# A change to a kernel

A Trainium2 kernel in raw Bass. Each change is traced through the code before it is run; then its result is given, and at the end why.

## The inputs

From the reference program:

~~~python
kernel_name = 'mk_decoder_preln_d2_seqx_r8_d2a8e2'
~~~

The reference program's inputs, by name, type and shape:

~~~text
x: float32 [16, 128, 128]
ctx_512: float32 [16, 120, 64]
L0_attn_W_in: float32 [128, 512]
L0_attn_W_delta: float32 [256, 256]
L0_attn_b_delta: float32 [256]
L0_attn_W_B: float32 [256, 16]
L0_attn_W_C: float32 [256, 16]
L0_attn_A_log: float32 [256, 16]
L0_attn_D_param: float32 [256]
L0_attn_W_out: float32 [256, 128]
L0_xattn_Wq: float32 [128, 128]
L0_xattn_bq: float32 [128]
L0_xattn_Wk: float32 [64, 128]
L0_xattn_bk: float32 [128]
L0_xattn_Wv: float32 [64, 128]
L0_xattn_bv: float32 [128]
L0_ffn_w_router: float32 [128, 8]
L0_ffn_w1: float32 [8, 128, 256]
L0_ffn_w3: float32 [8, 128, 256]
L0_ffn_w2: float32 [8, 256, 128]
L0_ffn_sw1: float32 [128, 256]
L0_ffn_sw3: float32 [128, 256]
L0_ffn_sw2: float32 [256, 128]
L1_attn_omega: float32 [1, 1, 256]
L1_attn_Win: float32 [512, 128]
L1_attn_Wl: float32 [256, 256]
L1_attn_bl: float32 [256]
L1_attn_Wv: float32 [256, 256]
L1_attn_bv: float32 [256]
L1_attn_Wout: float32 [128, 256]
L1_xattn_Wq: float32 [128, 128]
L1_xattn_bq: float32 [128]
L1_xattn_Wk: float32 [64, 128]
L1_xattn_bk: float32 [128]
L1_xattn_Wv: float32 [64, 128]
L1_xattn_bv: float32 [128]
L1_xattn_Wo: float32 [128, 128]
L1_xattn_bo: float32 [128]
L1_ffn_gate_wi: float32 [128, 512]
L1_ffn_gate_bi: float32 [512]
L1_ffn_gate_wo: float32 [512, 128]
L1_ffn_gate_bo: float32 [128]
L1_ffn_exp_wi: float32 [8, 128, 512]
L1_ffn_exp_bi: float32 [8, 512]
L1_ffn_exp_wo: float32 [8, 512, 128]
L1_ffn_exp_bo: float32 [8, 128]
~~~

## The kernel

This version passes the check below. Parts that the changes do not touch are left out, as marked.

~~~python
import numpy as np
import concourse.bass as bass
from concourse import mybir
from contextlib import ExitStack
F32 = mybir.dt.float32
BF16 = mybir.dt.bfloat16
F32R = mybir.dt.float32r
ALU = mybir.AluOpType
ACT = mybir.ActivationFunctionType
AX = mybir.AxisListType
P = 128
B, T, D = 16, 128, 128
N = B * T
GB = 4
NG = B // GB
GT = GB * T
DI = 256
HI = DI // P
NS = 16
LK, DC = 120, 64
E = 8
H0 = 256
# ... lines 23 to 25 left out
NH, DK = 16, 8
HQ = 4
EPS = 1e-5
SELU_L = 1.0507009873554805
SELU_A = 1.6732632423543772
SELU_LA = SELU_L * SELU_A
NLN = 6
EB = 8
UR = 8
def decoder_program(nc, a, out):
    with ExitStack() as ctx:
        def sb(name, shape, dt=F32):
            return ctx.enter_context(nc.sbuf_tensor(name, shape, dt))
        def sem(name):
            return ctx.enter_context(nc.semaphore(name))
        ps = ctx.enter_context(nc.psum_tensor("ps", [P, 8, GT], F32))
        X = sb("X", [P, B, D])
        LN = sb("LN", [P, 2, N])
        xn = LN[:, 0, :].rearrange("p (b d) -> p b d", b=B)
        xnT = LN[:, 1, :]
        stats = sb("stats", [P, B, 6])
        mv = sb("mv", [P, B, 2])
        rstd = sb("rstd", [P, B])
        mhalf = sb("mhalf", [P, B])
        ident = sb("ident", [P, P])
        ones = sb("ones", [P, P])
        sel = sb("sel", [3 * 32, 32, P], BF16)
        bc3 = sb("bc3", [3 * 32, N], BF16)
        hmask = sb("hmask", [P, HQ])
        tri = sb("tri", [P, E, E])
# ... lines 56 to 84 left out
        with nc.sbuf_tensor("R", [P, 4, 2, 2 * GT], F32) as R:
            pass
        sb("over_R0", [P, 2, 2 * GT])
        xhl = sb("xhl", [P, 2, N], F32R)
        whl = sb("whl", [P, 2, 2, GT], F32R)
        with nc.sbuf_tensor("G", [P, 6, HI, N], F32) as G:
# ... lines 91 to 93 left out
        kz = sb("kz", [P, 2, 2, HQ * LK], F32R)
        ew1 = R[:, 0, :, :].rearrange("p s (w n) -> p s w n", w=2)
        S = {}
        for name in (
            "x_in0", "x_in1", "x_in2", "x_in3", "w_mamba", "w_ctx", "w_lru", "w_att", "w_gate", "w_e0a", "w_e0b", "w_e1a", "w_e1b", "out_sent",
            "const", "const_rest", "dve_step", "act_step", "pool_step",
            "ln_stats", "ln_xn", "ln_tr", "ln_xnT", "ln_lo", "w_upper", "w_split",
            "in_mm", "in_silu", "dl_mm", "dl_abs", "dl_exp", "dl_relu", "dl_ln", "dl_done", "bc_mm", "bc_split",
            "diag_ready", "b_bcast", "c_bcast", "decay_0", "decay", "b_copied", "drive", "scanned", "hc", "y_acc", "y_gated", "a_out", "a_res",
            "q_mm", "q_ev", "k_mm", "k_ev", "v_mm", "v_ev", "sc_mm", "sc_max", "sc_exp", "pt_mm", "pt_ev", "pv_mm", "pv_res",
            "rt_mm", "rt_sub", "rt_exp", "rt_cw", "up_mm", "silu0", "hid0", "down0", "res0",
            "xz_mm", "xz_ev", "l_mm", "l_ev", "v2_mm", "v2_ev", "lam_done", "z_silu", "sq_done", "vv_mm", "vv_read", "nb_done",
            "w_done", "dots_in", "vl_done", "r_dot", "r_s", "r_r", "r_acc", "r_g", "r_h", "r_lm", "g1_ready", "d_out", "d_res",
# ... lines 107 to 113 left out
            def __init__(self, eng, s):
                self.eng, self.s, self.n = eng, s, 0
            def __call__(self, ins):
                self.n += 1
                ins.then_inc(self.s, 1)
                self.eng.wait_ge(self.s, self.n)
        block = ctx.enter_context(nc.Block())
        SPLIT = (0, 2, 3, 5)
        PARTS = ((0, 0), (0, 1), (1, 0))
        ln_bank = lambda i, g: g + 4 * (i == 5)
        wslot = lambda n: (n + 1) % 2
        N_E0, N_WIN1, N_GATE, N_E1 = 1, E + 2, E + 3, E + 4
        gcols = lambda g: slice(g * GT, (g + 1) * GT)
        gb = lambda g: slice(g * GB, (g + 1) * GB)
        GBUF = lambda i: G[:, i, :, :]
# ... lines 129 to 162 left out
        def bank(i, n=1):
            return ps[:, i:i + n, :]
        @block.sync
        def _(sp):
            for g in range(NG):
                sp.dma_start(X[:, gb(g), :], a["x"].rearrange("b t d -> t b d")[:, gb(g), :]).then_inc(S[f"x_in{g}"], 16)
            half = lambda ap: ap.rearrange("(k p) n -> p k n", p=P)
            row = lambda ap: ap.rearrange("(o n) -> o n", o=1)
            tiles = lambda ap: ap.rearrange("p (m n) -> p m n", n=P)
            def load(s, pairs):
                for name, src in pairs:
                    sp.dma_start(w[name][:], src).then_inc(S[s], 16)
            load("w_mamba", (("W_in", tiles(a["W_in"])), ("W_delta", half(a["W_delta"])), ("b_delta", a["b_delta"]),
                             ("W_BC", half(a["W_BC"])), ("A_log", half(a["A_log"])), ("D_param", a["D_param"]),
                             ("W_out", half(a["W_out"])), ("omega", a["omega"])))
            load("w_ctx", (("ctxT", a["ctxT"]), ("Wq0", a["Wq0"]), ("bq0", a["bq0"]), ("Wk0", a["Wk0"]),
                           ("Wv0", a["Wv0"]), ("router0", a["router0"])))
            load("w_lru", (("Win1", tiles(a["Win1"])), ("Wl", half(a["Wl"])), ("bl", a["bl"]),
                           ("Wv", half(a["Wv"])), ("bv", a["bv"]), ("Wout1", half(a["Wout1"]))))
            load("w_att", (("Wq1", a["Wq1"]), ("bq1", a["bq1"]), ("Wk1", a["Wk1"]), ("Wv1", a["Wv1"]),
                           ("Wo1", a["Wo1"]), ("bo1", row(a["bo1"]))))
            load("w_gate", (("gate_wi", tiles(a["gate_wi"])), ("gate_bi", a["gate_bi"]),
                            ("gate_wo", half(a["gate_wo"])), ("gate_bo", row(a["gate_bo"])),
                            ("exp_bi", a["exp_bi"]), ("exp_bo", a["exp_bo"])))
            def expert0(slot, s, w1, w3, w2):
                sp.dma_start(ew0[:, slot, 0, :], w1).then_inc(S[s], 16)
                sp.dma_start(ew0[:, slot, 1, :], w3).then_inc(S[s], 16)
                sp.dma_start(ew0[:, slot, 2, :].rearrange("p (m n) -> p m n", m=M0), half(w2)).then_inc(S[s], 16)
            expert0(0, "w_e0a", a["w1"][0], a["w3"][0], a["w2"][0])
            expert0(1, "w_e0b", a["w1"][1], a["w3"][1], a["w2"][1])
            for e in range(2, E + 1):
                sp.wait_ge(S["down0"], NG * (e - 1))
                if e < E:
                    expert0(e % 2, "w_e0b" if e % 2 else "w_e0a", a["w1"][e], a["w3"][e], a["w2"][e])
                else:
                    expert0(0, "w_e0a", a["sw1"], a["sw3"], a["sw2"])
            def expert1(slot, s, e):
                sp.dma_start(ew1[:, slot, 0, :], a["exp_wi"][e]).then_inc(S[s], 16)
                sp.dma_start(ew1[:, slot, 1, :].rearrange("p (m n) -> p m n", m=M1), half(a["exp_wo"][e])).then_inc(S[s], 16)
            sp.wait_ge(S["y_gated"], NG)
            for e in range(E):
                if e >= 2:
                    sp.wait_ge(S["down1"], NG * (e - 1))
                expert1(e % 2, "w_e1b" if e % 2 else "w_e1a", e)
            for g in range(NG):
                sp.wait_ge(S["res1"], NG * (E - 1) + g + 1)
                sp.dma_start(out.rearrange("b t d -> t b d")[:, gb(g), :], X[:, gb(g), :]).then_inc(S["out_sent"], 16)
            sp.wait_ge(S["out_sent"], 16 * NG)
        @block.gpsimd
        def _(pool):
            step = Chain(pool, S["pool_step"])
            gp = nc.gpsimd
            def normalize(i, groups=range(NG)):
                for g in groups:
                    pool.wait_ge(S["ln_stats"], i * NG + g + 1)
                    if i >= 1:
                        pool.wait_ge(S["ln_tr"], (i - 1) * NG + g + 1)
                    step(gp.tensor_tensor(rstd[:, gb(g)], small[:, 0, gb(g)], mhalf[:, gb(g)], ALU.pow))
                    for b in range(g * GB, (g + 1) * GB):
                        ins = gp.tensor_scalar(xn[:, b, :], X[:, b, :], mv[:, b, 0:1], rstd[:, b:b + 1], ALU.subtract, ALU.mult)
                    ins.then_inc(S["ln_xn"], 1)
            def split(n, src):
                step(gp.tensor_copy(whl[:, wslot(n), 0], src))
                gp.tensor_tensor(whl[:, wslot(n), 1], src, whl[:, wslot(n), 0].bitcast(F32), ALU.subtract).then_inc(S["w_split"], 1)
            step(gp.memset(mhalf[:], -0.5))
            step(gp.memset(ident[:], 0.0))
            gp.affine_select(out=ident[:], in_=ident[:], compare_op=ALU.not_equal, fill=1.0, base=0,
                             pattern=[[-1, P]], channel_multiplier=1).then_inc(S["const"], 1)
            normalize(0)
            gp.memset(ones[:], 1.0)
            step(gp.memset(sel[:], 0.0))
            for k in range(3):
                part = sel[32 * k:32 * k + 32, :, :]
                step(gp.affine_select(out=part, in_=part, compare_op=ALU.not_equal, fill=1.0, base=0,
                                      pattern=[[-1, 32], [0, P]], channel_multiplier=1))
# ... lines 238 to 242 left out
            for r in range(P // 32):
# ... lines 244 to 246 left out
                step(gp.affine_select(out=part, in_=part, compare_op=ALU.is_ge, fill=0.0, base=DK - 1,
                                      pattern=[[DK, HQ]], channel_multiplier=-1))
            gp.memset(cw1[:], 0.0).then_inc(S["const_rest"], 1)
            for g in range(NG):
                pool.wait_ge(S["dl_done"], 2 * g + 2)
                for n in range(NS):
                    i, j = g * NS + n, n % 2
                    pool.wait_ge(S["b_copied"], i + 1)
                    if i >= 2:
                        pool.wait_ge(S["scanned"], i - 1)
                    gp.tensor_tensor(
                        dBu[:, j, :].rearrange("p (h n) -> p h n", h=HI), duT[:, :, gcols(g)],
                        Bsb[:, j:j + 1, :].broadcast_to([P, HI, GT]), ALU.mult).then_inc(S["drive"], 1)
            step(gp.memset(nones[:], -1.0))
            normalize(1)
            def split_e0(e):
                pool.wait_ge(S["w_e0b" if e % 2 else "w_e0a"], 48 * (e // 2 + 1))
                if e >= 2:
                    pool.wait_ge(S["up_mm"], M0 * NG * (e - 1))
                split(N_E0 + e, ew0[:, e % 2, 0:2].rearrange("p w n -> p (w n)"))
            split_e0(0)
            split_e0(1)
            normalize(2)
            for e in range(2, E + 1):
                split_e0(e)
            pool.wait_ge(S["w_lru"], 16 * 6)
            pool.wait_ge(S["up_mm"], M0 * NG * E)
            split(N_WIN1, w["Win1"][:].rearrange("p m n -> p (m n)"))
            normalize(3)
            tok = lambda buf, g: buf[:, :, gcols(g)].rearrange("p h (b t) -> p h b t", b=GB)
            for g in range(NG):
                for buf, src, ready in ((vb, nb, "vv_read"), (vw, ww, "w_done")):
                    pool.wait_ge(S[ready], g + 1)
                    if buf is vb:
                        pool.wait_ge(S["nb_done"], g + 1)
                    gp.memset(tok(buf, g)[:, :, :, 0:1], 0.0)
                    gp.tensor_tensor(tok(buf, g)[:, :, :, 1:T], tok(vv, g)[:, :, :, 1:T], tok(src, g)[:, :, :, 0:T - 1],
                                     ALU.mult).then_inc(S["dots_in"], 1)
            at = lambda buf, t: buf.rearrange("p h (b t) -> p h b t", b=B)[:, :, :, bass.ds(t, 1)].rearrange("p h b o -> p h (b o)")
            def add_drive(t, k):
                pool.wait_ge(S["r_lm"], t)
                gp.tensor_tensor(grec[:, k % 2], lm[:, (k - 1) % 2, 0], at(nb, t), ALU.subtract).then_inc(S["r_g"], 1)
            with pool.Fori(0, T - 2 * UR + 1, UR) as t0:
                for k in range(1, UR + 1):
                    add_drive(t0 + k, k)
            for t in range(T - UR + 1, T):
                add_drive(t, t % UR)
            pool.wait_ge(S["hk_ev"], NG)
            step(gp.tensor_copy(khl[:, 0].bitcast(F32R), k1T))
            gp.tensor_tensor(khl[:, 1].bitcast(F32R), k1T, khl[:, 0], ALU.subtract).then_inc(S["hk_split"], 1)
            pool.wait_ge(S["d_out"], NG)
            step(gp.memset(vz, 0.0))
            normalize(4)
            def keys(b):
                if b >= 2:
                    pool.wait_ge(S["hs_mm"], 2 * (b - 1))
                for i in range(2):
                    ins = gp.tensor_tensor(kz[:, b % 2, i, :].rearrange("p (j k) -> p j k", j=HQ),
                                           khl[:, i, b, :].unsqueeze(1).broadcast_to([P, HQ, LK]),
                                           hmask[:].unsqueeze(2).broadcast_to([P, HQ, LK]), ALU.mult)
                ins.then_inc(S["kz_ready"], 1)
            pool.wait_ge(S["hk_split"], 1)
            keys(0)
            pool.wait_ge(S["bo_ev"], 1)
            pool.wait_ge(S["ln_xn"], 5 * NG)
            gp.tensor_tensor(X[:], X[:], bo_b.unsqueeze(1).broadcast_to([P, B, D]), ALU.add).then_inc(S["bo_add"], 1)
            for b in range(B):
                if b + 1 < B:
                    keys(b + 1)
                if b >= 2:
                    pool.wait_ge(S["ho_mm"], b - 1)
                for j in range(HQ):
                    ins = gp.tensor_copy(vz[0:LK, b % 2, j].rearrange("p (r i d) -> p r i d", r=4, i=HQ)[:, :, j, :],
                                         v1S[0:LK, b, :].rearrange("p (r i d) -> p r i d", r=4, i=HQ)[:, :, j, :])
                ins.then_inc(S["vz_ready"], 1)
                for q in range(2):
                    hh = slice(8 * q, 8 * q + 8)
                    pool.wait_ge(S["hs_inv"], 2 * b + q + 1)
                    if b:
                        pool.wait_ge(S["ht_mm"], 2 * b - 1 + q)
                    if q == 0 and b % GB == GB - 2 and b > GB:
                        normalize(5, (b // GB - 1,))
                    gp.tensor_tensor(n1[:, hh, :], e1[:, hh, :], small[:, 3, hh].unsqueeze(2).broadcast_to([P, 8, LK]), ALU.mult)\
                        .then_inc(S["hs_norm"], 1)
            pool.wait_ge(S["w_gate"], 16 * 6)
            split(N_GATE, w["gate_wi"][:].rearrange("p m n -> p (m n)"))
            def split_e1(e):
                pool.wait_ge(S["w_e1b" if e % 2 else "w_e1a"], 32 * (e // 2 + 1))
                if e >= 2:
                    pool.wait_ge(S["up1_mm"], M1 * NG * (e - 1))
                elif e == 1:
                    pool.wait_ge(S["gu_mm"], M1 * NG)
                split(N_E1 + e, ew1[:, e % 2, 0])
            normalize(5, (NG - 1,))
            for e in range(E):
                split_e1(e)
        @block.scalar
        def _(act):
            sc = nc.scalar
            step = Chain(act, S["act_step"])
            def xnT_copy(i, groups=range(NG)):
                for g in groups:
                    act.wait_ge(S["ln_tr"], i * NG + g + 1)
                    src = bank(ln_bank(i, g))[:, 0, :]
                    if i == 2:
                        sc.copy(xnT[:, gcols(g)], src)
                    sc.copy((xhl[:, 0] if i in SPLIT else xnT)[:, gcols(g)], src).then_inc(S["ln_xnT"], 1)
            act.wait_ge(S["w_mamba"], 16 * 8)
            sc.copy(whl[:, wslot(0), 0], w["W_in"][:].rearrange("p m n -> p (m n)")).then_inc(S["w_upper"], 1)
            step(sc.activation(negA[:].rearrange("p h n -> p (h n)"), w["A_log"][:].rearrange("p h n -> p (h n)"), ACT.Exp))
            step(sc.mul(negA[:].rearrange("p h n -> p (h n)"), negA[:].rearrange("p h n -> p (h n)"), -1.0))
            step(sc.activation(coef[:, 1, :], w["omega"][:], ACT.Abs))
            step(sc.activation(coef[:, 1, :], coef[:, 1, :], ACT.Exp, scale=-1.0))
            sc.activation(coef[:, 1, :], coef[:, 1, :], ACT.Ln, bias=1.0).then_inc(S["omega_ln"], 1)
            xnT_copy(0, (0,))
            for g in range(NG):
                if g + 1 < NG:
                    xnT_copy(0, (g + 1,))
                for m in range(4):
                    act.wait_ge(S["in_mm"], 4 * g + m + 1)
                    dst = uT if m < HI else zT
                    sc.activation(dst[:, m % HI, gcols(g)], bank(4 + m)[:, 0, :], ACT.Silu).then_inc(S["in_silu"], 1)
            for g in range(NG):
                for m in range(HI):
                    act.wait_ge(S["dl_mm"], HI * g + m + 1)
                    sc.activation(tmpT[:, m, gcols(g)], bank(2 * (g % 2) + m)[:, 0, :], ACT.Abs,
                                  bias=w["b_delta"][:, m:m + 1]).then_inc(S["dl_abs"], 1)
                act.wait_ge(S["dl_abs"], HI * (g + 1))
                sc.activation(tmpT[:, :, gcols(g)], tmpT[:, :, gcols(g)], ACT.Exp, scale=-1.0).then_inc(S["dl_exp"], 1)
            for g in range(NG):
                act.wait_ge(S["dl_exp"], g + 1)
                sc.activation(tmpT[:, :, gcols(g)], tmpT[:, :, gcols(g)], ACT.Ln, bias=1.0).then_inc(S["dl_ln"], 1)
            def b_copy(i):
                act.wait_ge(S["b_bcast"], i + 1)
                if i >= 2:
                    act.wait_ge(S["drive"], i - 1)
                sc.copy(Bsb[:, i % 2, :], bank(4)[:, 0, :]).then_inc(S["b_copied"], 1)
            b_copy(0)
            for g in range(NG):
                act.wait_ge(S["dl_done"], 2 * g + 1)
                for n in range(NS):
# ... lines 388 to 392 left out
                    for m in range(HI):
                        sc.activation(
                            bank(2 * j + m)[:, 0, :].rearrange("p (b t) -> p b t", b=GB)[:, :, 1:T],
                            dT[:, m, gcols(g)].rearrange("p (b t) -> p b t", b=GB)[:, :, 1:T], ACT.Exp,
                            scale=negA[:, m, n:n + 1]).then_inc(S["decay"], 1)
            act.wait_ge(S["y_gated"], NG)
            for g in range(NG):
                act.wait_ge(S["k_mm"], g + 1)
                sc.copy(kT[:, gb(g), :], bank(4 + g)[:, 0, 0:GB * LK].rearrange("p (b k) -> p b k", b=GB)).then_inc(S["k_ev"], 1)
            for g in range(NG):
                act.wait_ge(S["v_mm"], g + 1)
                sc.copy(vS[0:LK, gb(g), :], bank(4 + g)[0:LK, 0, :].rearrange("p (b d) -> p b d", b=GB)).then_inc(S["v_ev"], 1)
            xnT_copy(1)
            for g in range(NG):
                act.wait_ge(S["q_mm"], g + 1)
                sc.activation(qT[:, gcols(g)], bank(4 + g)[:, 0, :], ACT.Identity, bias=w["bq0"][:, 0:1]).then_inc(S["q_ev"], 1)
            for g in range(NG):
                act.wait_ge(S["sc_max"], g + 1)
                for b in range(GB):
                    sc.activation(pr[:, g * GB + b, :], bank(g)[:, 0, b * LK:(b + 1) * LK], ACT.Exp,
                                  bias=small[:, 1, g * GB + b:g * GB + b + 1],
                                  accum_out=small[:, 2, g * GB + b:g * GB + b + 1]).then_inc(S["sc_exp"], 1)
            xnT_copy(2)
            for i in range((E + 1) * NG):
                for m in range(M0):
                    k = M0 * i + m
                    act.wait_ge(S["up_mm"], k + 1)
                    if i >= 2:
                        act.wait_ge(S["hid0"], k + 1 - 2 * M0)
                    sc.activation(sh[:, i % 2, m * GT:(m + 1) * GT], bank(m)[:, 0, :], ACT.Silu).then_inc(S["silu0"], 1)
                if i == 0:
                    act.wait_ge(S["rt_sub"], 1)
                    sc.activation(router[:, 1, :, :], router[:, 0, :, :], ACT.Exp).then_inc(S["rt_exp"], 1)
            xnT_copy(3)
            act.wait_ge(S["coef_done"], 1)
            def xz_copy(g):
                for m in range(4):
                    act.wait_ge(S["xz_mm"], 4 * g + m + 1)
                    sc.copy((xi if m < HI else z1)[:, m % HI, gcols(g)], bank(4 + m)[:, 0, :]).then_inc(S["xz_ev"], 1)
            xz_copy(0)
            for g in range(NG):
# ... lines 434 to 445 left out
            for g in range(NG):
                act.wait_ge(S["hk_mm"], g + 1)
                sc.copy(k1T[:, gb(g), :], bank(4 + g)[:, 0, 0:GB * LK].rearrange("p (b k) -> p b k", b=GB)).then_inc(S["hk_ev"], 1)
            for g in range(NG):
                act.wait_ge(S["hv_mm"], g + 1)
                act.wait_ge(S["g1_ready"], NG)
                sc.copy(v1S[0:LK, gb(g), :], bank(4 + g)[0:LK, 0, :].rearrange("p (b d) -> p b d", b=GB)).then_inc(S["hv_ev"], 1)
            act.wait_ge(S["bo_mm"], 1)
            sc.copy(bo_b, bank(4)[:, 0, 0:P]).then_inc(S["bo_ev"], 1)
            xnT_copy(4)
            for g in range(NG):
                act.wait_ge(S["hq_mm"], g + 1)
                sc.activation(qhl[:, 0, gcols(g)], bank(4 + g)[:, 0, :], ACT.Identity, bias=w["bq1"][:, 0:1]).then_inc(S["hq_ev"], 1)
            def head_out_copy(b):
                act.wait_ge(S["ho_mm"], b + 1)
                if b:
                    act.wait_ge(S["hw_mm"], b)
                for r in range(4):
                    rows = slice(32 * r, 32 * r + 32)
                    ins = sc.copy(oT[rows, :], bank(6)[rows, 0, r * T:(r + 1) * T])
                ins.then_inc(S["ho_ev"], 1)
            for b in range(-1, B):
                if b >= 1:
                    head_out_copy(b - 1)
                for q in range(2):
# ... lines 471 to 476 left out
                    if b + 1 < B:
                        c = b + 1
                        act.wait_ge(S["hs_sub"], 2 * c + q + 1)
                        if c:
                            act.wait_ge(S["hs_norm"], 2 * c - 1 + q)
                        sc.activation(e1[:, 8 * q:8 * q + 8, :], p1[:, 8 * q:8 * q + 8, :], ACT.Exp,
                                      scale=float(DK) ** -0.5).then_inc(S["hs_exp"], 1)
            head_out_copy(B - 1)
            xnT_copy(5)
            def selu(i, slot, banks, lin_bias, exp_bias, mm_s, act_s):
                for m in range(M1):
                    act.wait_ge(S[mm_s], M1 * i + m + 1)
                    sc.activation(G[:, 0, slot, m * GT:(m + 1) * GT], banks[:, m, :], ACT.Exp, bias=exp_bias[m])
                    sc.activation(G[:, 1, slot, m * GT:(m + 1) * GT], banks[:, m, :], ACT.Relu, bias=lin_bias[m],
                                  scale=SELU_L).then_inc(S[act_s], 1)
            act.wait_ge(S["coef_sp"], 1)
            for g in range(NG):
# ... lines 494 to 505 left out
        def _(dve):
            v = nc.vector
            step = Chain(dve, S["dve_step"])
            def ln_stats(i, g):
                bs = range(g * GB, (g + 1) * GB)
                for b in bs:
                    ins = v.bn_stats(stats[:, b, :], X[:, b, :])
                step(ins)
                for b in bs:
                    ins = v.bn_aggr(mv[:, b, :], stats[:, b, :])
                step(ins)
                v.tensor_scalar(small[:, 0, gb(g)], mv[:, gb(g), 1], EPS, None, ALU.add).then_inc(S["ln_stats"], 1)
            def ln_lower(i, g):
                dve.wait_ge(S["ln_xnT"], i * NG + g + 1)
                v.tensor_tensor(xhl[:, 1, gcols(g)], bank(ln_bank(i, g))[:, 0, :], xhl[:, 0, gcols(g)].bitcast(F32),
                                ALU.subtract).then_inc(S["ln_lo"], 1)
            def layer_norm(i, complete):
                for g in range(NG + 2):
                    if g < NG:
                        complete(g)
                        ln_stats(i, g)
                    if g >= 2 and i in SPLIT:
                        ln_lower(i, g - 2)
# ... lines 529 to 542 left out
            def x_ready(g):
                dve.wait_ge(S[f"x_in{g}"], 16)
                if g == NG - 1:
                    dve.wait_ge(S["w_upper"], 1)
                    v.tensor_tensor(whl[:, wslot(0), 1], w["W_in"][:].rearrange("p m n -> p (m n)"),
                                    whl[:, wslot(0), 0].bitcast(F32), ALU.subtract).then_inc(S["w_split"], 1)
            layer_norm(0, x_ready)
            dve.wait_ge(S["w_mamba"], 16 * 8)
            dve.wait_ge(S["const"], 1)
            for m in range(HI):
                v.tensor_scalar(diagD[:, m, :], ident[:], w["D_param"][:, m:m + 1], None, ALU.mult).then_inc(S["diag_ready"], 1)
            step(v.tensor_scalar(coef[:, 0, :], w["omega"][:], 0.0, None, ALU.max))
            dve.wait_ge(S["omega_ln"], 1)
            step(v.tensor_tensor(coef[:, 3, :], coef[:, 0, :], coef[:, 1, :], ALU.add))
            v.tensor_scalar(coef[:, 2, :], coef[:, 3, :], -8.0, None, ALU.mult).then_inc(S["coef_done"], 1)
            def bc_split(g):
                dve.wait_ge(S["bc_mm"], g + 1)
                psBC = bank(4 + g)[0:2 * NS, 0, :]
                rem = yT[0:2 * NS, 0, gcols(g)]
                mid = yT[0:2 * NS, 1, gcols(g)].bitcast(BF16)[:, 0:GT]
                step(v.tensor_copy(bc3[0:32, gcols(g)], psBC))
                step(v.tensor_tensor(rem, psBC, bc3[0:32, gcols(g)], ALU.subtract))
                step(v.tensor_copy(mid, rem))
                v.tensor_copy(bc3[32:64, gcols(g)], mid)
                v.tensor_tensor(bc3[64:96, gcols(g)], rem, mid, ALU.subtract).then_inc(S["bc_split"], 1)
            def relu_delta(g):
                for m in range(HI):
                    dve.wait_ge(S["dl_abs"], HI * g + m + 1)
                    v.tensor_scalar(dT[:, m, gcols(g)], bank(2 * (g % 2) + m)[:, 0, :], w["b_delta"][:, m:m + 1], 0.0,
                                    ALU.add, ALU.max).then_inc(S["dl_relu"], 1)
            def delta_and_drive(g):
                dve.wait_ge(S["dl_ln"], g + 1)
                dve.wait_ge(S["dl_relu"], HI * (g + 1))
                v.tensor_tensor(dT[:, :, gcols(g)], dT[:, :, gcols(g)], tmpT[:, :, gcols(g)], ALU.add).then_inc(S["dl_done"], 1)
                dve.wait_ge(S["dl_done"], 2 * g + 1)
                v.tensor_tensor(duT[:, :, gcols(g)], dT[:, :, gcols(g)], uT[:, :, gcols(g)], ALU.mult).then_inc(S["dl_done"], 1)
# ... lines 579 to 607 left out
            def add_out(done, res):
                def complete(g):
                    dve.wait_ge(S[done], g + 1)
                    v.tensor_tensor(X[:, gb(g), :], X[:, gb(g), :], bank(g)[:, 0, :].rearrange("p (b d) -> p b d", b=GB),
                                    ALU.add).then_inc(S[res], 1)
                    dve.wait_ge(S[res], g + 1)
                return complete
# ... lines 615 to 622 left out
            def add_attended(g):
                dve.wait_ge(S["sc_exp"], GB * (g + 1))
                step(v.reciprocal(small[:, 3, gb(g)], small[:, 2, gb(g)]))
                dve.wait_ge(S["pv_mm"], g + 1)
                for b in range(GB):
                    bi = g * GB + b
                    v.scalar_tensor_tensor(X[:, bi, :], bank(g)[:, 0, b * D:(b + 1) * D], small[:, 3, bi:bi + 1], X[:, bi, :],
                                           ALU.mult, ALU.add).then_inc(S["pv_res"], 1)
                dve.wait_ge(S["pv_res"], GB * (g + 1))
            layer_norm(2, add_attended)
            def choose_experts():
                dve.wait_ge(S["rt_mm"], 1)
                lg = bank(7)[:, 0, 0:B * E].rearrange("p (b e) -> p b e", b=B)
                step(v.tensor_reduce(small[:, 1, :], lg, AX.X, ALU.max))
                v.tensor_tensor(router[:, 0], lg, small[:, 1, :].unsqueeze(2).broadcast_to([P, B, E]), ALU.subtract)\
                    .then_inc(S["rt_sub"], 1)
                dve.wait_ge(S["rt_exp"], 1)
                choose(router[:, 1], cw0[:, :, 0:E]).then_inc(S["rt_cw"], 1)
                dve.wait_ge(S["rt_cw"], 1)
            def add_expert(i, cw, e, dn, rs):
                g = i % NG
                dve.wait_ge(S[dn], i + 1)
                for b in range(GB):
                    bi = g * GB + b
                    ins = v.scalar_tensor_tensor(X[:, bi, :], bank(4 + i % 2)[:, 0, b * D:(b + 1) * D], cw[:, bi, e:e + 1],
                                                 X[:, bi, :], ALU.mult, ALU.add)
                ins.then_inc(S[rs], 1)
# ... lines 650 to 670 left out
            def v_and_square(g):
                for m in range(HI):
                    dve.wait_ge(S["v2_mm"], HI * g + m + 1)
                    v.tensor_scalar(vv[:, m, gcols(g)], bank(2 - 2 * m)[:, 0, :], w["bv"][:, m:m + 1], None, ALU.add)\
                        .then_inc(S["v2_ev"], 1)
                dve.wait_ge(S["v2_ev"], HI * (g + 1))
                v.tensor_tensor(sq[:, :, gcols(g)], vv[:, :, gcols(g)], vv[:, :, gcols(g)], ALU.mult).then_inc(S["sq_done"], 1)
# ... lines 678 to 698 left out
            def to_next(t, k):
                src = lamvl.rearrange("p i h (b t) -> p i h b t", b=B)[:, :, :, :, bass.ds(t + 1, 1)]
                h = at(xi, t).unsqueeze(1).broadcast_to([P, 2, HI, B])
                return v.tensor_tensor(lm[:, k % 2], src.rearrange("p i h b o -> p i h (b o)"), h, ALU.mult)
# ... lines 703 to 735 left out
            def head_sums(b, q):
                hh = slice(8 * q, 8 * q + 8)
                dve.wait_ge(S["hs_exp"], 2 * b + q + 1)
                step(v.tensor_reduce(small[:, 2, hh], e1[:, hh, :], AX.X, ALU.add))
                if b:
                    dve.wait_ge(S["hs_norm"], 2 * b - 1 + q)
                v.reciprocal(small[:, 3, hh], small[:, 2, hh]).then_inc(S["hs_inv"], 1)
# ... lines 743 to 774 left out
            def selu_sum(i, slot, a_s, h_s):
                dve.wait_ge(S[a_s], M1 * (i + 1))
                step(v.tensor_scalar(G[:, 0, slot, :], G[:, 0, slot, :], 1.0, 1.0, ALU.min, ALU.subtract))
                v.scalar_tensor_tensor(G[:, 2, slot, :], G[:, 0, slot, :], SELU_LA, G[:, 1, slot, :], ALU.mult,
                                       ALU.add).then_inc(S[h_s], 1)
# ... lines 780 to 825 left out
        def _(pe):
            mm = nc.tensor.matmul
            def transpose_xn(i, g):
                pe.wait_ge(S["ln_xn"], i * NG + g + 1)
                for b in range(GB):
                    ins = nc.tensor.transpose(bank(ln_bank(i, g))[:, 0, b * T:(b + 1) * T], xn[:, g * GB + b, :], ident[:])
                ins.then_inc(S["ln_tr"], 1)
            def down(i, ks, lhs, rhs, o, width=D):
                for b in range(GB):
                    for k in range(ks):
                        ins = mm(bank(o)[:, 0, b * width:(b + 1) * width], lhs(k, b), rhs(k), start=k == 0, stop=k == ks - 1)
                return ins
            def up(out, n, m, g):
                for k, (i, j) in enumerate(PARTS):
                    ins = mm(out, whl[:, wslot(n), i, m * P:(m + 1) * P], xhl[:, j, gcols(g)], start=k == 0, stop=k == 2)
                return ins
# ... lines 842 to 871 left out
            def broadcast(bank_i, r, g, s):
                mm(bank(bank_i)[:, 0, :], sel[:, r, :], bc3[:, gcols(g)],
                   start=True, stop=True).then_inc(S[s], 1)
            def b_ahead(n, g, i):
                pe.wait_ge(S["b_copied"], i + 2)
                broadcast(4, n, g, "b_bcast")
            def c_row(n, g, i):
                pe.wait_ge(S["hc"], i)
                broadcast(5, n + NS, g, "c_bcast")
            def y_sum(i, j, last=False):
                pe.wait_ge(S["hc"], i + 1)
                for m in range(HI):
                    ins = mm(bank(6 + m)[:, 0, :], ident[:], hC[:, j, m * GT:(m + 1) * GT], start=False, stop=last,
                             skip_group_check=True)
                ins.then_inc(S["y_acc"], 1)
# ... lines 887 to 974 left out
            pe.wait_ge(S["w_lru"], 16 * 6)
            pe.wait_ge(S["w_split"], N_WIN1 + 1)
            def xz(g):
                pe.wait_ge(S["ln_lo"], 2 * NG + g + 1)
                if g == 0:
                    pe.wait_ge(S["res0"], (E + 1) * NG)
                for m in range(4):
                    if g:
                        pe.wait_ge(S["xz_ev"], 4 * g - 3 + m)
                    up(bank(4 + m)[:, 0, :], N_WIN1, m, g).then_inc(S["xz_mm"], 1)
            def lam_or_v(g, wt, banks, done, freed):
                for m in range(HI):
                    if freed[m][1] > 0:
                        pe.wait_ge(S[freed[m][0]], freed[m][1])
                    for k in range(HI):
                        ins = mm(bank(banks[m])[:, 0, :], wt[:, k, m * P:(m + 1) * P], xi[:, k, gcols(g)],
                                 start=k == 0, stop=k == HI - 1)
                    ins.then_inc(S[done], 1)
            def v_dot_v(g):
                pe.wait_ge(S["sq_done"], g + 1)
                if g:
                    pe.wait_ge(S["vv_read"], g)
                for k in range(HI):
                    ins = mm(bank(3)[:, 0, :], ones[:], sq[:, k, gcols(g)], start=k == 0, stop=k == HI - 1)
                ins.then_inc(S["vv_mm"], 1)
            xz(0)
            for g in range(NG):
# ... lines 1002 to 1004 left out
                if g == 0:
                    pe.wait_ge(S["ln_lo"], 3 * NG)
                lam_or_v(g, w["Wl"], (0, 1), "l_mm", (("v2_ev", HI * g), ("l_ev", HI * g)))
                lam_or_v(g, w["Wv"], (2, 0), "v2_mm", (("v2_ev", HI * g - 1), ("l_ev", HI * g + 1)))
# ... lines 1009 to 1016 left out
            def dot(t, k):
                pe.wait_ge(S["r_lm"], t - 1)
                for h in range(HI):
                    ins = mm(ps[:, k % 4, bass.ds(col(t, k), B)], ones[:], lm[:, k % 2, 1, h, :], start=False, stop=h == HI - 1,
                             skip_group_check=True)
                ins.then_inc(S["r_dot"], 1)
# ... lines 1023 to 1030 left out
                    .then_inc(S["d_out"], 1)
            pe.wait_ge(S["w_att"], 16 * 6)
            for g in range(NG):
                mm(bank(4 + g)[:, 0, 0:GB * LK], w["Wk1"][:], w["ctxT"][:, gb(g), :].rearrange("p b k -> p (b k)"),
                   start=True, stop=True).then_inc(S["hk_mm"], 1)
            for g in range(NG):
                transpose_xn(4, g)
                pe.wait_ge(S["hk_ev"], g + 1)
                for b in range(GB):
                    ins = mm(bank(4 + g)[0:LK, 0, b * D:(b + 1) * D], w["ctxT"][:, g * GB + b, :], w["Wv1"][:], start=True, stop=True)
                ins.then_inc(S["hv_mm"], 1)
            pe.wait_ge(S["hv_ev"], 1)
            mm(bank(4)[:, 0, 0:P], ones[0:1, :], w["bo1"][:], start=True, stop=True).then_inc(S["bo_mm"], 1)
            pe.wait_ge(S["hv_ev"], NG)
            pe.wait_ge(S["bo_ev"], 1)
            for g in range(NG):
                pe.wait_ge(S["ln_xnT"], 4 * NG + g + 1)
                mm(bank(4 + g)[:, 0, :], w["Wq1"][:], xnT[:, gcols(g)], start=True, stop=True).then_inc(S["hq_mm"], 1)
            def head_scores(b, q):
                pe.wait_ge(S["kz_ready"], b + 1)
                for r in range(2 * q, 2 * q + 2):
                    rows = slice(32 * r, 32 * r + 32)
                    for n, (i, j) in enumerate(((0, 0), (0, 1), (1, 0))):
                        ins = mm(bank(r)[:, 0, 0:HQ * LK], qhl[rows, i, b * T:(b + 1) * T], kz[rows, b % 2, j, :],
                                 start=n == 0, stop=n == 2)
                ins.then_inc(S["hs_mm"], 1)
            def head_values(b):
                pe.wait_ge(S["ht_ev"], 2 * b + 2)
                pe.wait_ge(S["vz_ready"], b + 1)
                if b:
                    pe.wait_ge(S["ho_ev"], b)
                for j in range(HQ):
                    ins = mm(bank(6)[:, 0, :].rearrange("p (r q) -> p r q", r=4), vz[0:LK, b % 2, j, :],
                             n1T[0:LK].rearrange("p (r j) q -> p j r q", j=HQ)[:, j], start=j == 0, stop=j == HQ - 1)
                ins.then_inc(S["ho_mm"], 1)
            def head_out(b):
                pe.wait_ge(S["ho_ev"], b + 1)
                if b:
                    pe.wait_ge(S["hw_res"], b)
                mm(bank(7)[:, 0, 0:P], oT, w["Wo1"][:], start=True, stop=True).then_inc(S["hw_mm"], 1)
            pe.wait_ge(S["hq_lo"], NG)
            head_scores(0, 0)
# ... lines 1073 to 1091 left out
            def logits(g):
                pe.wait_ge(S["g_hid"], g + 1)
                for b in range(GB):
                    o = bank(4 + g)[:, 0, b * D:(b + 1) * D]
                    for m in range(M1):
                        mm(o, G[:, 2, g % 2, m * GT + b * T:m * GT + (b + 1) * T], w["gate_wo"][:, m, :], start=m == 0, stop=False)
                    ins = mm(o, ones[0:1, :], w["gate_bo"][:], start=False, stop=True)
                ins.then_inc(S["gl_mm"], 1)
            pe.wait_ge(S["w_split"], N_GATE + 1)
            for g in range(NG):
                pe.wait_ge(S["ln_lo"], 3 * NG + g + 1)
                if g == 0:
                    pe.wait_ge(S["hs_sub"], 2 * B)
# ... lines 1105 to 1147 left out
def kernel(**inputs):
# ... lines 1149 to 1152 left out
    I = {k: _np.asarray(v) for k, v in inputs.items()}
# ... lines 1154 to 1169 left out
    for name, src in (("Win1", "Win"), ("Wl", "Wl"), ("Wv", "Wv"), ("Wout1", "Wout")):
# ... lines 1171 to 1178 left out
    for name, v in lay.items():
        v = _np.ascontiguousarray(v)
        arrays[f"in_{name}_dram"] = v
        args[name] = nc.dram_tensor(f"in_{name}_dram", v.shape, _mybir.dt.from_np(v.dtype), kind="ExternalInput").ap()
    res = nc.dram_tensor("out_0_dram", (B, T, D), F32, kind="ExternalOutput").ap()
# ... lines 1184 to 1187 left out
~~~

## The check

Each version is built for the chip and then run in the instruction-level simulator with its race detector on. The run must end, and the outputs must be finite and agree with the reference within bounds. A version can fail by a data race, a semaphore race, a deadlock, NaN or inf, wrong values, a read of memory that it has not written, or a refusal by the build. The simulator fills memory that was never written with NaN and refuses most reads of bytes that still belong to an earlier tile.

## Change 1, to the kernel above

~~~diff
--- before.py
+++ after.py
@@ -46,6 +46,7 @@
         stats = sb("stats", [P, B, 6])
         mv = sb("mv", [P, B, 2])
         rstd = sb("rstd", [P, B])
+        nmean, shift = stats[:, :, 0], stats[:, :, 1]
         mhalf = sb("mhalf", [P, B])
         ident = sb("ident", [P, P])
         ones = sb("ones", [P, P])
@@ -97,7 +98,7 @@
         for name in (
             "x_in0", "x_in1", "x_in2", "x_in3", "w_mamba", "w_ctx", "w_lru", "w_att", "w_gate", "w_e0a", "w_e0b", "w_e1a", "w_e1b", "out_sent",
             "const", "const_rest", "dve_step", "act_step", "pool_step",
-            "ln_stats", "ln_xn", "ln_tr", "ln_xnT", "ln_lo", "w_upper", "w_split",
+            "ln_stats", "ln_scale", "ln_xn", "ln_tr", "ln_xnT", "ln_lo", "w_upper", "w_split",
             "in_mm", "in_silu", "dl_mm", "dl_abs", "dl_exp", "dl_relu", "dl_ln", "dl_done", "bc_mm", "bc_split",
             "diag_ready", "b_bcast", "c_bcast", "decay_0", "decay", "b_copied", "drive", "scanned", "hc", "y_acc", "y_gated", "a_out", "a_res",
             "q_mm", "q_ev", "k_mm", "k_ev", "v_mm", "v_ev", "sc_mm", "sc_max", "sc_exp", "pt_mm", "pt_ev", "pv_mm", "pv_res",
@@ -212,15 +213,11 @@
         def _(pool):
             step = Chain(pool, S["pool_step"])
             gp = nc.gpsimd
-            def normalize(i, groups=range(NG)):
+            def ln_scale(i, groups=range(NG)):
                 for g in groups:
                     pool.wait_ge(S["ln_stats"], i * NG + g + 1)
-                    if i >= 1:
-                        pool.wait_ge(S["ln_tr"], (i - 1) * NG + g + 1)
                     step(gp.tensor_tensor(rstd[:, gb(g)], small[:, 0, gb(g)], mhalf[:, gb(g)], ALU.pow))
-                    for b in range(g * GB, (g + 1) * GB):
-                        ins = gp.tensor_scalar(xn[:, b, :], X[:, b, :], mv[:, b, 0:1], rstd[:, b:b + 1], ALU.subtract, ALU.mult)
-                    ins.then_inc(S["ln_xn"], 1)
+                    gp.tensor_tensor(shift[:, gb(g)], nmean[:, gb(g)], rstd[:, gb(g)], ALU.mult).then_inc(S["ln_scale"], 1)
             def split(n, src):
                 step(gp.tensor_copy(whl[:, wslot(n), 0], src))
                 gp.tensor_tensor(whl[:, wslot(n), 1], src, whl[:, wslot(n), 0].bitcast(F32), ALU.subtract).then_inc(S["w_split"], 1)
@@ -228,7 +225,7 @@
             step(gp.memset(ident[:], 0.0))
             gp.affine_select(out=ident[:], in_=ident[:], compare_op=ALU.not_equal, fill=1.0, base=0,
                              pattern=[[-1, P]], channel_multiplier=1).then_inc(S["const"], 1)
-            normalize(0)
+            ln_scale(0)
             gp.memset(ones[:], 1.0)
             step(gp.memset(sel[:], 0.0))
             for k in range(3):
@@ -258,7 +255,7 @@
                         dBu[:, j, :].rearrange("p (h n) -> p h n", h=HI), duT[:, :, gcols(g)],
                         Bsb[:, j:j + 1, :].broadcast_to([P, HI, GT]), ALU.mult).then_inc(S["drive"], 1)
             step(gp.memset(nones[:], -1.0))
-            normalize(1)
+            ln_scale(1)
             def split_e0(e):
                 pool.wait_ge(S["w_e0b" if e % 2 else "w_e0a"], 48 * (e // 2 + 1))
                 if e >= 2:
@@ -266,13 +263,13 @@
                 split(N_E0 + e, ew0[:, e % 2, 0:2].rearrange("p w n -> p (w n)"))
             split_e0(0)
             split_e0(1)
-            normalize(2)
+            ln_scale(2)
             for e in range(2, E + 1):
                 split_e0(e)
             pool.wait_ge(S["w_lru"], 16 * 6)
             pool.wait_ge(S["up_mm"], M0 * NG * E)
             split(N_WIN1, w["Win1"][:].rearrange("p m n -> p (m n)"))
-            normalize(3)
+            ln_scale(3)
             tok = lambda buf, g: buf[:, :, gcols(g)].rearrange("p h (b t) -> p h b t", b=GB)
             for g in range(NG):
                 for buf, src, ready in ((vb, nb, "vv_read"), (vw, ww, "w_done")):
@@ -296,7 +293,7 @@
             gp.tensor_tensor(khl[:, 1].bitcast(F32R), k1T, khl[:, 0], ALU.subtract).then_inc(S["hk_split"], 1)
             pool.wait_ge(S["d_out"], NG)
             step(gp.memset(vz, 0.0))
-            normalize(4)
+            ln_scale(4)
             def keys(b):
                 if b >= 2:
                     pool.wait_ge(S["hs_mm"], 2 * (b - 1))
@@ -325,7 +322,7 @@
                     if b:
                         pool.wait_ge(S["ht_mm"], 2 * b - 1 + q)
                     if q == 0 and b % GB == GB - 2 and b > GB:
-                        normalize(5, (b // GB - 1,))
+                        ln_scale(5, (b // GB - 1,))
                     gp.tensor_tensor(n1[:, hh, :], e1[:, hh, :], small[:, 3, hh].unsqueeze(2).broadcast_to([P, 8, LK]), ALU.mult)\
                         .then_inc(S["hs_norm"], 1)
             pool.wait_ge(S["w_gate"], 16 * 6)
@@ -337,20 +334,30 @@
                 elif e == 1:
                     pool.wait_ge(S["gu_mm"], M1 * NG)
                 split(N_E1 + e, ew1[:, e % 2, 0])
-            normalize(5, (NG - 1,))
+            ln_scale(5, (NG - 1,))
             for e in range(E):
                 split_e1(e)
         @block.scalar
         def _(act):
             sc = nc.scalar
             step = Chain(act, S["act_step"])
-            def xnT_copy(i, groups=range(NG)):
-                for g in groups:
-                    act.wait_ge(S["ln_tr"], i * NG + g + 1)
-                    src = bank(ln_bank(i, g))[:, 0, :]
-                    if i == 2:
-                        sc.copy(xnT[:, gcols(g)], src)
-                    sc.copy((xhl[:, 0] if i in SPLIT else xnT)[:, gcols(g)], src).then_inc(S["ln_xnT"], 1)
+            def normalize(i, g):
+                act.wait_ge(S["ln_scale"], i * NG + g + 1)
+                for b in range(g * GB, (g + 1) * GB):
+                    ins = sc.activation(xn[:, b, :], X[:, b, :], ACT.Identity, scale=rstd[:, b:b + 1], bias=shift[:, b:b + 1])
+                ins.then_inc(S["ln_xn"], 1)
+            def copy_xnT(i, g):
+                act.wait_ge(S["ln_tr"], i * NG + g + 1)
+                src = bank(ln_bank(i, g))[:, 0, :]
+                if i == 2:
+                    sc.copy(xnT[:, gcols(g)], src)
+                sc.copy((xhl[:, 0] if i in SPLIT else xnT)[:, gcols(g)], src).then_inc(S["ln_xnT"], 1)
+            def layer_norm(i):
+                for g in range(NG + 1):
+                    if g < NG:
+                        normalize(i, g)
+                    if g:
+                        copy_xnT(i, g - 1)
             act.wait_ge(S["w_mamba"], 16 * 8)
             sc.copy(whl[:, wslot(0), 0], w["W_in"][:].rearrange("p m n -> p (m n)")).then_inc(S["w_upper"], 1)
             step(sc.activation(negA[:].rearrange("p h n -> p (h n)"), w["A_log"][:].rearrange("p h n -> p (h n)"), ACT.Exp))
@@ -358,10 +365,13 @@
             step(sc.activation(coef[:, 1, :], w["omega"][:], ACT.Abs))
             step(sc.activation(coef[:, 1, :], coef[:, 1, :], ACT.Exp, scale=-1.0))
             sc.activation(coef[:, 1, :], coef[:, 1, :], ACT.Ln, bias=1.0).then_inc(S["omega_ln"], 1)
-            xnT_copy(0, (0,))
-            for g in range(NG):
-                if g + 1 < NG:
-                    xnT_copy(0, (g + 1,))
+            for g in range(NG):
+                normalize(0, g)
+                if 1 <= g < NG - 1:
+                    copy_xnT(0, g - 1)
+            for g in range(NG):
+                if g >= 1 and g + 1 < NG:
+                    copy_xnT(0, g + 1)
                 for m in range(4):
                     act.wait_ge(S["in_mm"], 4 * g + m + 1)
                     dst = uT if m < HI else zT
@@ -402,7 +412,7 @@
             for g in range(NG):
                 act.wait_ge(S["v_mm"], g + 1)
                 sc.copy(vS[0:LK, gb(g), :], bank(4 + g)[0:LK, 0, :].rearrange("p (b d) -> p b d", b=GB)).then_inc(S["v_ev"], 1)
-            xnT_copy(1)
+            layer_norm(1)
             for g in range(NG):
                 act.wait_ge(S["q_mm"], g + 1)
                 sc.activation(qT[:, gcols(g)], bank(4 + g)[:, 0, :], ACT.Identity, bias=w["bq0"][:, 0:1]).then_inc(S["q_ev"], 1)
@@ -412,7 +422,7 @@
                     sc.activation(pr[:, g * GB + b, :], bank(g)[:, 0, b * LK:(b + 1) * LK], ACT.Exp,
                                   bias=small[:, 1, g * GB + b:g * GB + b + 1],
                                   accum_out=small[:, 2, g * GB + b:g * GB + b + 1]).then_inc(S["sc_exp"], 1)
-            xnT_copy(2)
+            layer_norm(2)
             for i in range((E + 1) * NG):
                 for m in range(M0):
                     k = M0 * i + m
@@ -423,7 +433,7 @@
                 if i == 0:
                     act.wait_ge(S["rt_sub"], 1)
                     sc.activation(router[:, 1, :, :], router[:, 0, :, :], ACT.Exp).then_inc(S["rt_exp"], 1)
-            xnT_copy(3)
+            layer_norm(3)
             act.wait_ge(S["coef_done"], 1)
             def xz_copy(g):
                 for m in range(4):
@@ -452,7 +462,7 @@
                 sc.copy(v1S[0:LK, gb(g), :], bank(4 + g)[0:LK, 0, :].rearrange("p (b d) -> p b d", b=GB)).then_inc(S["hv_ev"], 1)
             act.wait_ge(S["bo_mm"], 1)
             sc.copy(bo_b, bank(4)[:, 0, 0:P]).then_inc(S["bo_ev"], 1)
-            xnT_copy(4)
+            layer_norm(4)
             for g in range(NG):
                 act.wait_ge(S["hq_mm"], g + 1)
                 sc.activation(qhl[:, 0, gcols(g)], bank(4 + g)[:, 0, :], ACT.Identity, bias=w["bq1"][:, 0:1]).then_inc(S["hq_ev"], 1)
@@ -481,8 +491,12 @@
                             act.wait_ge(S["hs_norm"], 2 * c - 1 + q)
                         sc.activation(e1[:, 8 * q:8 * q + 8, :], p1[:, 8 * q:8 * q + 8, :], ACT.Exp,
                                       scale=float(DK) ** -0.5).then_inc(S["hs_exp"], 1)
+                if b % GB == GB - 2 and b > GB:
+                    normalize(5, b // GB - 1)
             head_out_copy(B - 1)
-            xnT_copy(5)
+            normalize(5, NG - 1)
+            for g in range(NG):
+                copy_xnT(5, g)
             def selu(i, slot, banks, lin_bias, exp_bias, mm_s, act_s):
                 for m in range(M1):
                     act.wait_ge(S[mm_s], M1 * i + m + 1)
@@ -514,6 +528,7 @@
                 for b in bs:
                     ins = v.bn_aggr(mv[:, b, :], stats[:, b, :])
                 step(ins)
+                v.tensor_scalar(nmean[:, gb(g)], mv[:, gb(g), 0], -1.0, None, ALU.mult)
                 v.tensor_scalar(small[:, 0, gb(g)], mv[:, gb(g), 1], EPS, None, ALU.add).then_inc(S["ln_stats"], 1)
             def ln_lower(i, g):
                 dve.wait_ge(S["ln_xnT"], i * NG + g + 1)
~~~

### Trace

1. The hunks in the diff's order.
 - Names: `nmean, shift = stats[:, :, 0], stats[:, :, 1]`, two views of `stats`, with no new storage.
 - Semaphores: adds `ln_scale`.
 - Pool: `normalize` becomes `ln_scale`, which writes `rstd` and `shift`. The wait on `ln_tr`, the write of `xn` and the increment of `ln_xn` go away. The calls for layers 0 to 5 stay in their places.
 - ACT: adds `normalize(i, g)` (reads `X`, `rstd`, `shift`; writes `xn`; increments `ln_xn`), `copy_xnT` and `layer_norm(i)`. Layer 0 is interleaved by hand, layers 1 to 4 call `layer_norm`, and layer 5 is split by group.
 - DVE: one added `tensor_scalar` that writes `nmean`.

2. Legality and values. `shift[:, gb(g)]` and `nmean[:, gb(g)]` are [128, 4] fp32 views with an element step of 6, in SBUF, with partitions from dim 0. `scale=rstd[:, b:b + 1]` and `bias=shift[:, b:b + 1]` are [128, 1] operands of an activation, which the Trainium skill's ScalarE page allows as per-partition pointers, applied as `scale * in + bias`. The result is x·rstd − mean·rstd, the same quantity as before. No memory is added beyond one semaphore.

3. Does `nmean` damage `stats` while it is still needed? `bn_aggr` reads `stats`, then `step(ins)` waits for the last `bn_aggr`, and only then is field 0 overwritten. DVE is strict FIFO, and the last `bn_aggr` is the one waited on. Group g touches only its own four batches. The views hold written bytes: field 0 by the new `tensor_scalar`, field 1 by Pool's multiply.

4. Does Pool see `nmean`? The increment of `ln_stats` sits on the next DVE instruction (`small[:, 0, ...]`), behind the `nmean` write in the same FIFO. Pool waits for `i * NG + g + 1`: 1 for layer 0 group 0, 10 for layer 2 group 1, 24 for layer 5 group 3. `step` orders `rstd` before `shift` reads it. `ln_scale` rises once per group, and only on Pool, so ACT's threshold `i * NG + g + 1` names exactly the right group.

5. Layer 0 on ACT. The first loop runs normalize 0; normalize 1, copy 0; normalize 2, copy 1; normalize 3. The second loop gives copy 2 at g = 1 and copy 3 at g = 2. All four copies occur, in order. DVE's `ln_lower(0, 0)` at its g = 2 needs `ln_xnT` ≥ 1, which copy 0 supplies before ACT waits for group 2. DVE's g = 3 needs copy 1, while ACT's normalize 3 needs statistics that DVE issues before `ln_lower(0, 1)`. No cycle shows among these. The PE lines for this layer are left out.

6. The removed wait on `ln_tr` of the previous layer guarded `xn` against overwrite before its transpose. ACT now writes `xn`, and it has itself passed `act.wait_ge(S["ln_tr"], i * NG + g + 1)` for every group in `copy_xnT` before the next layer's normalize. For layer 1, `ln_tr` ≥ 4 was reached in the second loop. That closes the question about the removed wait.

7. Layers 1 to 3. `layer_norm(i)` runs n0, n1, c0, n2, c1, n3, c2, c3. Each copy needs a transpose of a group already normalized. The calls stand where only the copies stood: layer 1 after `k_mm` and `v_mm` waits, layer 3 after all `silu0` work. Whether PE puts a layer-1 transpose ahead of a `v_mm` matmul lies in lines left out, so nothing is claimed there. The move does raise a question for layer 4: does ACT, before its call, wait for PE work that PE issues behind a transpose?

8. Layer 4 on PE is printed: `for g in range(NG): transpose_xn(4, g)`, then `pe.wait_ge(S["hk_ev"], g + 1)`, then four matmuls and `ins.then_inc(S["hv_mm"], 1)`. `transpose_xn(4, 0)` begins with `pe.wait_ge(S["ln_xn"], i * NG + g + 1)`, here 4·4 + 0 + 1 = 17. So the first increment of `hv_mm` stands behind `ln_xn` ≥ 17 in the PE stream.

9. Layer 4 on ACT is also printed: the `hk_mm` loop gives `hk_ev` 1 to 4. Then `for g in range(NG): act.wait_ge(S["hv_mm"], g + 1)` with the `v1S` copy; then `bo_mm` and the copy to `bo_b`; then `layer_norm(4)`. The first increment of `ln_xn` for layer 4 is in `normalize(4, 0)` within that last call.

10. Counting `ln_xn`: the only increment in the new code is in ACT's `normalize`, once per group. Layers 0 to 3 give 16. The 17th requires ACT to pass `hv_mm` ≥ 1. `hv_mm` ≥ 1 requires PE to pass `ln_xn` ≥ 17. Each waits for the other. Before the change Pool issued the 17th increment from its own queue after `d_out`, so ACT's place did not matter.

11. Could an unseen line break the cycle? The diff adds only the `ln_xn` increment in ACT's function, and removes Pool's. The ACT lines from the `hk_mm` loop to `layer_norm(4)` are contiguous in print, and so are the PE lines from `w_att` to the `hv_mm` increment. A wait on a queue holds everything behind it in that engine's stream, so neither stream can slip past. Timing cannot alter this.

12. Others stop behind it: Pool in `pool.wait_ge(S["ln_xn"], 5 * NG)` needs 20, behind `bo_ev` ≥ 1, which ACT also never gives. The output stores need `res1`, which is never reached.

13. Layer 5 for completeness: ACT calls `normalize(5, 0)` at b = 6, 1 at b = 10, 2 at b = 14 and 3 after the last head. Pool computes the scale for those groups at b = 6, 10 and 14 and at the end. The placement matches Pool's, and `bo_add` still waits for all layer-4 reads of `X`. This part is not reached.

14. Next-layer reuse of `stats` and `rstd`: `ln_stats(i + 1, g)` follows the update of `X`, which follows matmuls fed by the transposes of layer i, and each of those follows `ln_xn` from ACT. The reads of `shift` and `rstd` therefore precede the rewrite. No race is found ahead of the stall in the printed lines.

15. Weighing: the circular wait in steps 8 to 10 holds on every schedule. An earlier stall in layer 1 is possible in the lines left out, and would be the same kind of failure. The forecast is that the run stops with ACT at `hv_mm` ≥ 1 and PE at `ln_xn` ≥ 17, if not sooner in the same manner.

Verdict before the run: it deadlocks (chance of passing: 2 in 100).

### Result

The version deadlocked.

~~~text
DeadlockException: Deadlock detected!
simulate(): machine quiescent with 52 timeline(s) still parked — deadlock:
  core 0 I-128: parked on SemWait { wait: SyncWait { sync_type: semaphore, id: 234, ant_name: Some("down1"), wait_mode: sem_ge_imm, wait_value: Some(4), wait_reg: None }, receive_overhead_ns: 0 }
  core 0 I-1854: parked on SemWait { wait: SyncWait { sync_type: semaphore, id: 203, ant_name: Some("hv_mm"), wait_mode: sem_ge_imm, wait_value: Some(1), wait_reg: None }, receive_overhead_ns: 4 }
  core 0 I-4508: parked on SemWait { wait: SyncWait { sync_type: semaphore, id: 198, ant_name: Some("hq_ev"), wait_mode: sem_ge_imm, wait_value: Some(1), wait_reg: None }, receive_overhead_ns: 7 }
  core 0 I-665: parked on SemWait { wait: SyncWait { sync_type: semaphore, id: 206, ant_name: Some("bo_ev"), wait_mode: sem_ge_imm, wait_value: Some(1), wait_reg: None }, receive_overhead_ns: 8 }
[cut]
~~~

## Trying a fix

Steps 8 to 10 found it: I-1854, parked on `hv_mm` ≥ 1, is ACT; PE's `ln_xn` ≥ 17 is presumably in the cut part. `normalize(4, g)` must precede ACT's `hv_mm` wait for g; `copy_xnT` can stay after `bo_ev`.

~~~diff
--- before.py
+++ after.py
@@ -458,4 +458,5 @@
                 sc.copy(k1T[:, gb(g), :], bank(4 + g)[:, 0, 0:GB * LK].rearrange("p (b k) -> p b k", b=GB)).then_inc(S["hk_ev"], 1)
             for g in range(NG):
+                normalize(4, g)
                 act.wait_ge(S["hv_mm"], g + 1)
                 act.wait_ge(S["g1_ready"], NG)
@@ -463,5 +464,6 @@
             act.wait_ge(S["bo_mm"], 1)
             sc.copy(bo_b, bank(4)[:, 0, 0:P]).then_inc(S["bo_ev"], 1)
-            layer_norm(4)
+            for g in range(NG):
+                copy_xnT(4, g)
             for g in range(NG):
                 act.wait_ge(S["hq_mm"], g + 1)
~~~

ACT now supplies `ln_xn` 17 to 20, each before its wait for `hv_mm` 1 to 4. Pool's `ln_scale(4)` needs `hk_ev` ≥ 4, already given, and `d_out`, which PE gives earlier. The original `hv_mm` already depended on the same statistics. In layer 5, Pool's scale precedes the `hs_norm` that ACT has passed. Left-out PE lines of layer 5, and the new rounding of x·rstd − mean·rstd, remain the risks; both look small. Chance of passing: 84 in 100.

The patched version passed the check.

The run confirms that the cycle is gone and the program ends within bounds; it was not run on a chip. The patch cures the fault. For layer 4 it gives up the alternation of `normalize` and `copy_xnT`, and each `v1S` copy now stands behind `normalize(4, g)`. `normalize(4, 1)` to `normalize(4, 3)` also stand behind ACT's wait for `g1_ready` ≥ 4, whose producer is in lines left out; the passing run shows that this closes no cycle. All four calls ahead of the loop would break the printed cycle too; that form was not run. "Pool's scale precedes the `hs_norm` that ACT has passed" holds for groups 0 to 2; group 3's scale follows Pool's last `hs_norm`.

## Why change 1 failed

The rule is the code's own: a wait holds everything behind it in its engine's stream, so two streams stop for good when each holds the increment that the other awaits. The same PE order stood in the passing kernel. There Pool's own `normalize(4)` supplied the 17th `ln_xn` after `d_out`, independent of `hv_mm`. A chip would hang as well, since the waits cannot be satisfied; that was not run.

The trace in hindsight. Steps 8 to 10 decided it, and their count holds. Step 12 puts `bo_ev` ahead of Pool's `ln_xn` wait for 20, and that is where Pool stopped. Step 15 left open a stall in layer 1, from PE lines left out in step 7. The result settles that: the run reached layer 4, so no earlier layer stalled. Step 5 also left PE lines out, and layer 0 ran through. Steps 13 and 14, on layer 5 and on reuse of `stats` and `rstd`, find no fault; the failing run did not reach layer 5, and the patched version keeps that code and passed.

To carry over. When a producer moves to another engine's queue, list what that queue waits for ahead of its new place, and check whether any of those increments depends, directly or through other queues, on a wait for the moved producer.
